# A change to a kernel

A Trainium2 kernel in raw Bass. Each change is traced through the code before it is run; then its result is given, and at the end why.

## The inputs

From the reference program:

~~~python
kernel_name = 'mk_flamingo_gated_d1_seqx_r2_c4f081'
~~~

The reference program's inputs, by name, type and shape:

~~~text
x: float32 [8, 100, 1024]
ctx_512: float32 [8, 722, 256]
g_xattn: float32 [1]
g_ffn: float32 [1]
L0_xattn_Wq: float32 [1024, 1024]
L0_xattn_Wkv_expand: float32 [2048, 256]
L0_xattn_Wout: float32 [1024, 1024]
L0_ffn_w1: float32 [4096, 1024]
L0_ffn_w2: float32 [1024, 4096]
~~~

## The kernel

This version passes the check below. Parts that the changes do not touch are left out, as marked.

~~~python
from contextlib import ExitStack
import concourse.bass as bass
from concourse import mybir
# ... lines 4 to 10 stand in the diff
P = 128
B, S, H = 8, 100, 1024
L = 256
HD = 64
F = 4096
N = B * S
HALF = N // 2
HB = B // 2
KC = H // P
LC = L // P
FC = F // P
LN_EPS = 1e-5
# ... lines 23 to 54 stand in the diff
        k_T = region_h[:, 2 * N:4 * N].rearrange("p (r t) -> p r t", r=2)
        v_rows = region_h[0:S, 4 * N:4 * N + 2 * B * P].rearrange("p (r b f) -> p r b f", r=2, b=B)
        xc_rows = region_h[0:S, 0:HB * H].rearrange("p (b f) -> p b f", b=HB)
        xi_rows = region_h[0:S, HB * H:HB * H + H].bitcast(I16).rearrange("p (r f) -> p r f", r=2)
# ... lines 59 to 61 left out
        NSM = 3
# ... lines 63 to 66 left out
        region_c = sb("region_c", [P, LC * N], F32)
        ctx_sb = region_c[:].rearrange("p (c t) -> p c t", c=LC)
# ... lines 69 to 78 left out
        diag = sb("diag", [S, 2, HALF], F32)
        ident = sb("ident", [P, P], F32)
        ident_b = sb("ident_b", [P, P], BF16)
        ones = sb("ones", [P, P], F32)
# ... lines 83 to 88 stand in the diff
        srcp = sb("srcp", [S, 2, HB], F32)
        gates = sb("gates", [P, 2], F32)
# ... lines 91 to 130 stand in the diff
            p, i = divmod(n, NTILE)
            return (0, 12, 22, 34)[p] + i // (PER, PER, PER, 2)[p]
        tiles_of = {}
# ... lines 134 to 136 left out
        LAST_SLOT = slot_of(NT - 1)
# ... lines 138 to 154 left out
                        10: [("root", 1)], 12: [("round", 4)], 13: [("round", 5)], 14: [("xq", 4)],
                        15: [("round", 6)], 16: [("xq", 5)], 17: [("round", 7)], 18: [("xq", 6)], 19: [("xq", 7)],
                        20: [("d", 1)]}
# ... lines 158 to 180 stand in the diff
                    sp.dma_start(stage[:, n % NSTAGE, :], (w1, w2)[p // 2][i]).then_inc(stage_in[n % NSTAGE], 16)
            for half in range(2):
                for o in range(KC):
                    u = KC * half + o
                    sp.wait_ge(y_added, u + 1)
                    sp.dma_start(out_t[o, :, half * HALF:(half + 1) * HALF], y_sb[:, u % 2, :])\
                        .then_inc(y_out[u % 2], 16)
            for r in range(2):
                sp.wait_ge(y_out[r], 16 * KC)
        @block.gpsimd
        def _(pool):
            pool.memset(ident[:], 0.0).then_inc(pool_own, 1)
            pool.memset(ident_b[:], 0.0).then_inc(pool_own, 1)
            pool.memset(mask[:], 0.0).then_inc(pool_own, 1)
            pool.memset(ones[:], 1.0).then_inc(consts_made, 1)
            pool.wait_ge(pool_own, 3)
            for m in (ident, ident_b):
                pool.affine_select(out=m[:], in_=m[:], compare_op=ALU.not_equal, fill=1.0, base=0,
                                   pattern=[[-1, P]], channel_multiplier=1).then_inc(consts_made, 1)
            pool.affine_select(out=mask[:], in_=mask[:], compare_op=ALU.is_ge, fill=NEG, base=0,
                               pattern=[[-1, S]], channel_multiplier=1).then_inc(consts_made, 1)
            def round_tile(n):
# ... lines 203 to 206 left out
                    pool.wait_ge(scale_done, p // 2 + 1)
                if t >= NWI:
# ... lines 209 to 214 stand in the diff
                    pool.wait_ge(max_done, s + 1)
                    nc.gpsimd.tensor_tensor(sm[:, r], sm[:, r], smax[:, s % 2, :].to_broadcast([S, HB, S]),
                                            ALU.subtract).then_inc(shifted, 1)
                tiles = [n for n in tiles_of.get(s, []) if n // NTILE % 2 == 1]
                for n in tiles[0:1]:
                    round_tile(n)
                if s < NGROUP:
# ... lines 222 to 227 stand in the diff
                pool.wait_ge(s_out, half + 1)
                for j in range(FC):
# ... lines 230 to 232 left out
                    nc.gpsimd.tensor_tensor(h, h, s_bc, ALU.mult).then_inc(h_mul, 1)
        @block.scalar
# ... lines 235 to 258 stand in the diff
                w = stage[:, n % NSTAGE, :]
# ... lines 260 to 272 stand in the diff
                    act.wait_ge(p_turned, g + 1)
                    if g >= 2:
                        act.wait_ge(pv_done, g - 1)
                    nc.scalar.copy(pT[:, g % 2, :], bank[5 + g % 2][0:S, 0:HALF]).then_inc(pT_out, 1)
# ... lines 277 to 289 stand in the diff
                        abs_tile(n)
            def centre(n):
                act.wait_ge(mean_done, n + 1)
                if n == 0:
                    act.wait_ge(pv_done, NGROUP)
                if n == HB:
                    act.wait_ge(xi_done, HB)
                for t in range(2):
                    ins = nc.scalar.activation(xc_rows[:, n % HB, t * 512:(t + 1) * 512],
                                               bank[3 + 2 * (n % 2) + t][0:S, :], ACT.Identity,
                                               bias=tiny[:, 7, n:n + 1])
                ins.then_inc(xc_done, 1)
            def ln2_root(half):
                act.wait_ge(ln2_var, half + 1)
                hs = slice(half * HB, (half + 1) * HB)
                root(tiny[:, 1, hs], tiny[:, 0, hs]).then_inc(ln2_sd, 1)
            def round_x(n):
# ... lines 307 to 309 left out
                nc.scalar.activation(xi_rows[:, n % 2, :], xc_rows[:, n % HB, :], ACT.Copy,
                                     scale=tiny[:, 5, n:n + 1]).then_inc(xi_done, 1)
            def copy_xq(n):
                act.wait_ge(xq_turned, n + 1)
                src = bank[7][:, 0:KC * S // 2].bitcast(BF16).rearrange("p (c t) -> p c t", c=KC)
                nc.scalar.copy(xq_T[:, :, n * S:(n + 1) * S], src).then_inc(xq_out, 1)
            def copy_d(half):
                act.wait_ge(d_done, half + 1)
                nc.scalar.copy(d_bc[:, half, :], bank[7][:, 0:HALF]).then_inc(d_out, 1)
            def gelu(half, j):
# ... lines 320 to 323 left out
                elif q == 0:
                    act.wait_ge(o_done, 2 * KC)
                nc.scalar.activation(h_ring[:, q % HSLOTS, :], bank[q % 3][:, 0:HALF], ACT.Gelu).then_inc(h_done, 1)
            def round_h(q):
# ... lines 328 to 332 left out
                nc.scalar.copy(hint[:, q % 2, :], h_ring[:, q % HSLOTS, :]).then_inc(h_int, 1)
            def copy_s(half):
# ... lines 335 to 340 left out
                nc.scalar.copy(e_bc[:, half, :], bank[4][:, 0:HALF]).then_inc(s_out, 1)
# ... lines 342 to 367 left out
        def _(dve):
            count = [0]
            def link(ins):
                count[0] += 1
                ins.then_inc(dve_own, 1)
                dve.wait_ge(dve_own, count[0])
            def masked_(ins):
                ins.then_inc(masked, 1)
                dve.wait_ge(masked, s + 1)
            def inv_root(hs):
                ve, sd, r, t = (tiny[:, i, hs] for i in range(4))
                link(nc.vector.reciprocal(r, sd))
                link(nc.vector.tensor_tensor(t, r, r, ALU.mult))
# ... lines 381 to 407 stand in the diff
                nc.vector.tensor_copy(v_rows[:, c % 2, half * HB:(half + 1) * HB, :],
                                      bank[u % 3][0:S, :].rearrange("p (b f) -> p b f", b=HB)).then_inc(v_out, 1)
            def clip_tile(n):
                p, i = divmod(n, NTILE)
                t = p // 2 * NTILE + i
                dve.wait_ge(w_int, t + 1)
                if t == 0:
                    dve.wait_ge(tr1_done, 2 * KC)
                if t == NTILE:
                    dve.wait_ge(proj_done, UNITS * KC)
                wq = (w1_q, w2_q)[p // 2]
                dst = wq[:, i] if p < 2 else wq[:, i // 4, i % 4 * KC:(i % 4 + 1) * KC]
                nc.vector.tensor_scalar(dst, wint[:, t % NWI, :].rearrange("p (k m) -> p k m", k=KC), 1.0, -1.0,
                                        ALU.min, ALU.max, saturate=False).then_inc(w_quant, 1)
            def sum_columns(w):
                dve.wait_ge(abs_done, NTILE * (w + 1))
                nc.vector.tensor_reduce(wtot[:, w, 0:1], wsum[:, w, :], AX.X, ALU.add).then_inc(sums_done, 1)
            def finish_scale(w):
                dve.wait_ge(tot_done, w + 1)
                link(nc.vector.tensor_scalar(wtot[:, w, 1:2], bank[7][:, 0:1], 1.0 / (F * H), Q_EPS,
                                             ALU.mult, ALU.max))
# ... lines 429 to 443 stand in the diff
                    dve.wait_ge(consts_made, 4)
                if s >= NSM:
                    dve.wait_ge(p_turned, s - NSM + 1)
                masked_(nc.vector.tensor_tensor(sm[:, r], bank[3 + s % 2][0:S, 0:HALF].rearrange("p (b k) -> p b k", b=HB),
                                             mask[:].unsqueeze(1).to_broadcast([S, HB, S]), ALU.add))
# ... lines 449 to 454 stand in the diff
                if s in SUM_SLOT:
                    sum_columns(SUM_SLOT[s])
                dve.wait_ge(exp_done, s + 1)
                link(nc.vector.tensor_reduce(ssum[:, s % 2, :], sm[:, r], AX.X, ALU.add))
                if s >= 2:
                    dve.wait_ge(normed, s - 1)
                nc.vector.reciprocal(srcp[:, s % 2, :], ssum[:, s % 2, :]).then_inc(rcp_done, 1)
            def gated_add(u):
                half, o = divmod(u, KC)
# ... lines 464 to 472 stand in the diff
                for t in range(2):
                    last = nc.vector.bn_stats(bn[:, n, t, :], bank[3 + 2 * (n % 2) + t][0:S, :])
                link(last)
                link(nc.vector.bn_aggr(mv[:, n, :], bn[:, n, :, :]))
                nc.vector.tensor_scalar(tiny[:, 7, n:n + 1], mv[:, n, 0:1], -1.0, None, ALU.mult).then_inc(mean_done, 1)
            def ln2_absmax(n):
                dve.wait_ge(xc_done, n + 1)
                link(nc.vector.tensor_reduce(tiny[:, 4, n:n + 1], xc_rows[:, n % HB, :], AX.X, ALU.max,
                                             apply_absolute_value=True))
            def ln2_var_step(half):
                hs = slice(half * HB, (half + 1) * HB)
                nc.vector.tensor_scalar(tiny[:, 0, hs], mv[:, hs, 1], LN_EPS, None, ALU.add).then_inc(ln2_var, 1)
            def ln2_scales(half):
                hs = slice(half * HB, (half + 1) * HB)
# ... lines 487 to 492 left out
                nc.vector.scalar_tensor_tensor(k, t, Q_MAX, r, ALU.mult, ALU.mult).then_inc(k_done, 1)
# ... lines 494 to 497 left out
            def spread(r, v):
                return nc.vector.tensor_tensor(diag[:, r, :].rearrange("p (b k) -> p b k", b=HB),
                                               ident[0:S, 0:S].unsqueeze(1).to_broadcast([S, HB, S]),
                                               v.to_broadcast([S, HB, S]), ALU.mult)
            def cast_x(n):
                dve.wait_ge(xi_done, n + 1)
# ... lines 504 to 514 stand in the diff
                        clip_tile(n)
                o = u - KC
                if 1 <= o <= 4:
                    ln2_stats(o - 1)
                if 2 <= o <= 5:
# ... lines 520 to 525 left out
                    cast_x(1)
                if o == 6:
                    cast_x(2)
                if o == 7:
                    cast_x(3)
            for s in (48, 49):
                for n in tiles_of[s]:
                    clip_tile(n)
            def scale_block(q):
                dve.wait_ge(f1_done, q + 1)
                if q % FC == 0:
                    dve.wait_ge(d_out, q // FC + 1)
                nc.vector.tensor_tensor(bank[q % 3][:, 0:HALF], bank[q % 3][:, 0:HALF], d_bc[:, q // FC, :], ALU.mult)\
                    .then_inc(f1_scaled, 1)
            def run_max(g):
# ... lines 541 to 543 left out
                if g % (FC // HG) == 0:
                    if g:
                        dve.wait_ge(run_turned, 1)
                    nc.vector.tensor_reduce(run, h, AX.X, ALU.max, apply_absolute_value=True).then_inc(run_done, 1)
# ... lines 548 to 551 left out
            def cast_h(q):
                dve.wait_ge(h_int, q + 1)
                half, j = divmod(q, FC)
                if q == 0:
                    dve.wait_ge(xq_turned, B)
# ... lines 557 to 588 left out
            for u in range(2 * KC):
# ... lines 590 to 601 left out
                dve.wait_ge(y_scaled, u + 1)
                nc.vector.tensor_tensor(y, y, x2_T[:, o, half * HALF:(half + 1) * HALF], ALU.add).then_inc(y_added, 1)
# ... lines 604 to 650 stand in the diff
                for b in range(HB):
                    t = slice((half * HB + b) * S, (half * HB + b + 1) * S)
                    last = nc.tensor.matmul(bank[3 + g % 2][0:S, b * S:(b + 1) * S], q_T[rows, c % 2, t],
                                            k_T[rows, c % 2, t], start=True, stop=True)
                last.then_inc(scores_done, 1)
            def turn_p(g):
# ... lines 657 to 659 left out
                for b in range(HB):
                    last = nc.tensor.transpose(bank[5 + g % 2][0:S, b * S:(b + 1) * S], sm[:, g % NSM, b, :],
                                               ident[0:S, 0:S])
                last.then_inc(p_turned, 1)
            def weigh_v(g):
                c, half, h = g // 4, g // 2 % 2, g % 2
# ... lines 666 to 672 stand in the diff
                    last = nc.tensor.matmul(bank[7][HD * h:HD * (h + 1), b * S:(b + 1) * S],
                                            v_rows[:, c % 2, half * HB + b, HD * h:HD * (h + 1)],
# ... lines 675 to 698 stand in the diff
                    pe.wait_ge((masked, pT_out)[n], NGROUP)
                else:
                    pe.wait_ge(xc_done, n - 1)
                for c in range(KC):
                    last = nc.tensor.transpose(bank[3 + 2 * (n % 2) + c // 4][0:S, c % 4 * P:(c % 4 + 1) * P],
                                               x2_T[:, c, n * S:(n + 1) * S], ident[:])
                last.then_inc(x2_turned, 1)
            def turn_xq(n):
# ... lines 707 to 714 left out
                for c in range(KC):
                    last = nc.tensor.transpose(out[:, c * S:(c + 1) * S], xb_rows[:, n % 2, c * P:(c + 1) * P],
                                               ident_b[0:S, 0:S])
                last.then_inc(xq_turned, 1)
# ... lines 719 to 723 left out
            def hidden(q):
                half, j = divmod(q, FC)
                if q < 3:
                    pe.wait_ge(x2_out, 2 * KC)
# ... lines 728 to 733 left out
                for k in range(KC):
                    last = nc.tensor.matmul(bank[q % 3][:, 0:HALF], w1_q[:, j, k, :],
                                            xq_T[:, k, half * HALF:(half + 1) * HALF],
                                            start=(k == 0), stop=(k == KC - 1))
                last.then_inc(f1_done, 1)
            def turn_run(half):
                pe.wait_ge(run_done, FC // HG * (half + 1))
                for b in range(HB):
                    last = nc.tensor.transpose(bank[3][0:S, b * P:(b + 1) * P], run[:, b * S:(b + 1) * S], ident[:])
                last.then_inc(run_turned, 1)
# ... lines 744 to 748 left out
            def output(u):
# ... lines 750 to 759 left out
                for k in range(FC):
                    last = nc.tensor.matmul(bank[q % 3][:, 0:HALF], w2_q[:, o, k, :], hq[half][:, k, :],
                                            start=(k == 0), stop=(k == FC - 1))
# ... lines 763 to 786 stand in the diff
                    turn_x2(o)
                if o in (6, 7):
# ... lines 789 to 803 left out
def kernel(x, ctx_512, g_xattn, g_ffn, L0_xattn_Wq, L0_xattn_Wkv_expand, L0_xattn_Wout, L0_ffn_w1, L0_ffn_w2):
# ... lines 805 to 807 left out
    def a(v):
        return np.asarray(v)
    x, ctxs = a(x), a(ctx_512)
    def tiles(w):
        o, i = w.shape
        return w.reshape(o // P, P, i // P, P).transpose(0, 3, 2, 1)
    wkv = a(L0_xattn_Wkv_expand)
    arrays = {
# ... lines 816 to 823 stand in the diff
        "g_ffn": np.broadcast_to(a(g_ffn).reshape(1, 1), (P, 1)),
    }
    arrays["w1"] = arrays["w1"].reshape(FC, P, H)
# ... lines 827 to 830 left out
    out = nc.dram_tensor("out_t", (KC, P, N), F32, kind="ExternalOutput").ap()
# ... lines 832 to 835 left out
~~~

## The check

Each version is built for the chip and then run in the instruction-level simulator with its race detector on. The run must end, and the outputs must be finite and agree with the reference within bounds. A version can fail by a data race, a semaphore race, a deadlock, NaN or inf, wrong values, a read of memory that it has not written, or a refusal by the build. The simulator fills memory that was never written with NaN and refuses most reads of bytes that still belong to an earlier tile.

## Change 1, to the kernel above

~~~diff
--- before.py
+++ after.py
@@ -4,7 +4,9 @@
 F32 = mybir.dt.float32
 BF16 = mybir.dt.bfloat16
 F8 = mybir.dt.float8e4
+F16 = mybir.dt.float16
 I16 = mybir.dt.int16
+I32 = mybir.dt.int32
 ALU = mybir.AluOpType
 ACT = mybir.ActivationFunctionType
 AX = mybir.AxisListType
@@ -23,32 +25,40 @@
 Q_EPS = 1e-5
 Q_MAX = 127.0
 NEG = -3.0e38
+TINY = 1e-30
+EXPONENT = 0x7F800000
+TOP = 2.0 ** 14
+XN_SCALE = 2.0 ** 10
 NSTAGE = 4
 NTILE = FC
 NWI = 3
+NJOB = 2 * KC
 HG = 4
 HSLOTS = FC + HG
 NGROUP = 4 * KC
-def flamingo_layer(nc, x_tok, x_t, ctx_t, wqkv, wout, w1, w2, g_attn, g_ffn, out_t):
+def flamingo_layer(nc, x_tok, x_t, ctx_t, wq, wkv, wv, wout, w1, w2, g_attn, g_ffn, out_t):
     with ExitStack() as ctx:
         def sb(name, shape, dt):
             return ctx.enter_context(nc.sbuf_tensor(name, shape, dt))
         def sem(name):
             return ctx.enter_context(nc.semaphore(name))
         region_x = sb("region_x", [P, KC * N], F32)
-        xn_T = region_x[:].rearrange("p (c t) -> p c t", c=KC)
-        x2_T = xn_T
+        xn_T = region_x[:].bitcast(F16).rearrange("p (s c t) -> p s c t", s=2, c=KC)
+        x2_T = region_x[:].rearrange("p (c t) -> p c t", c=KC)
         region_aw = sb("region_aw", [P, max(KC * N + KC * H, HSLOTS * HALF)], F32)
-        attn_T = region_aw[:, 0:KC * N].rearrange("p (c t) -> p c t", c=KC)
-        wout_sb = region_aw[:, KC * N:KC * N + KC * H].rearrange("p (o k m) -> p o k m", o=KC, k=KC)
+        attn_T = region_aw[:, 0:KC * N].bitcast(F16).rearrange("p (s c t) -> p s c t", s=2, c=KC)
+        wout_p = region_aw[:, KC * N:KC * N + KC * H].bitcast(F16).rearrange("p (s o f) -> p s o f", s=2, o=KC)
+        wv_all = region_aw[:, 0:LC * H]
         h_ring = region_aw[:, 0:HSLOTS * HALF].rearrange("p (s t) -> p s t", s=HSLOTS)
         region_w1 = sb("region_w1", [P, B * H], F32)
         x_rows = region_w1[0:S, :].rearrange("p (b f) -> p b f", b=B)
         w1_q = region_w1[:].bitcast(F8).rearrange("p (j k m) -> p j k m", j=FC, k=KC)
         hq_b = region_w1[:, 0:FC * HALF // 2].bitcast(BF16).rearrange("p (j t) -> p j t", j=FC)
         region_w2 = sb("region_w2", [P, B * H], F32)
-        QKV_COLS = (KC + 2 * LC) * P
-        wqkv_sb = region_w2[:, 0:2 * QKV_COLS].rearrange("p (r k m) -> p r k m", r=2, m=P)
+        wq_raw = region_w2[:, 0:2 * H].rearrange("p (r f) -> p r f", r=2)
+        wkv_sb = region_w2[:, 2 * H:3 * H].rearrange("p (r k m) -> p r k m", r=2, m=P)
+        wq_p = region_w2[:, 3 * H:5 * H].bitcast(F16).rearrange("p (r s f) -> p r s f", r=2, s=2)
+        wout_raw = region_w2[:, 5 * H:8 * H].rearrange("p (r f) -> p r f", r=3)
         w2_q = region_w2[:].bitcast(F8).rearrange("p (o k m) -> p o k m", o=KC, k=FC)
         region_h = sb("region_h", [P, FC * HALF // 2], F32)
         q_T = region_h[:, 0:2 * N].rearrange("p (r t) -> p r t", r=2)
@@ -83,6 +93,8 @@
         mask = sb("mask", [S, S], F32)
         bn = sb("bn", [S, B, 2, 6], F32)
         mv = sb("mv", [S, B, 2], F32)
+        sums = sb("sums", [S, 2, B], F32)
+        scratch = region_aw[0:S, LC * H:LC * H + H]
         tiny = sb("tiny", [S, 8, B], F32)
         smax = sb("smax", [S, 2, HB], F32)
         ssum = sb("ssum", [S, 2, HB], F32)
@@ -91,40 +103,52 @@
         gt = sb("gt", [P, 2], F32)
         wsum = sb("wsum", [P, 2, NTILE], F32)
         wtot = sb("wtot", [P, 2, 4], F32)
+        wm = sb("wm", [P, NJOB + 2], F32)
+        wg = sb("wg", [P, NJOB + 2], F32)
+        ws = sb("ws", [P, NJOB + 1], F32)
+        wi = sb("wi", [P, NJOB + 1], F32)
         bank = [ctx.enter_context(nc.psum_tensor(f"bank{i}", [P, 512], F32)) for i in range(8)]
         x_in = [sem(f"x_in{b}") for b in range(B)]
-        ctx_in, g_in, wout_in, xT_in = (sem(n) for n in ("ctx_in", "g_in", "wout_in", "xT_in"))
+        ctx_in, g_in, xT_in = (sem(n) for n in ("ctx_in", "g_in", "xT_in"))
         y_out = [sem(f"y_out{r}") for r in range(2)]
-        wqkv_in = [sem(f"wqkv_in{r}") for r in range(2)]
+        wq_in = [sem(f"wq_in{r}") for r in range(2)]
+        wkv_in = [sem(f"wkv_in{r}") for r in range(2)]
+        wout_in = [sem(f"wout_in{r}") for r in range(3)]
+        wm_done, wg_done, ws_done, w_hi, w_lo, attn_lo, xn_hi, xn_lo, ln1_act, wv_in, v_wm, v_wg, v_ws, act_own = (
+            sem(n) for n in ("wm_done", "wg_done", "ws_done", "w_hi", "w_lo", "attn_lo", "xn_hi", "xn_lo",
+                             "ln1_act", "wv_in", "v_wm", "v_wg", "v_ws", "act_own"))
         stage_in = [sem(f"stage_in{r}") for r in range(NSTAGE)]
-        (consts_made, dve_own, act_own, pool_own, ln1_var, ln1_sd, x_normed, tr1_done, xn_act, xn_dve,
+        (consts_made, dve_own, pool_own, ln1_var, ln1_sd, x_normed, tr1_done,
          proj_done, qk_out, v_out, scores_done, masked, max_done, shifted, exp_done, rcp_done, normed,
          p_turned, pT_out, pv_done, attn_out, abs_done, sums_done, tot_done, scale_done, w_int, w_quant,
          o_done, x2_out, x2_turned, mean_done, xc_done, ln2_var, ln2_sd, k_done, xi_done, xb_done, xq_turned,
          xq_out, d_diag, d_done, d_out, f1_done, f1_scaled, h_done, run_done, run_turned, se_diag, se_done,
          s_out, h_mul, h_int, hq_done, f2_done, y_scaled, y_added, gate_done) = (sem(n) for n in (
-            "consts_made", "dve_own", "act_own", "pool_own", "ln1_var", "ln1_sd", "x_normed", "tr1_done",
-            "xn_act", "xn_dve", "proj_done", "qk_out", "v_out", "scores_done", "masked", "max_done", "shifted",
+            "consts_made", "dve_own", "pool_own", "ln1_var", "ln1_sd", "x_normed", "tr1_done",
+            "proj_done", "qk_out", "v_out", "scores_done", "masked", "max_done", "shifted",
             "exp_done", "rcp_done", "normed", "p_turned", "pT_out", "pv_done", "attn_out", "abs_done",
             "sums_done", "tot_done", "scale_done", "w_int", "w_quant", "o_done", "x2_out", "x2_turned",
             "mean_done", "xc_done", "ln2_var", "ln2_sd", "k_done", "xi_done", "xb_done", "xq_turned", "xq_out",
             "d_diag", "d_done", "d_out", "f1_done", "f1_scaled", "h_done", "run_done", "run_turned", "se_diag",
             "se_done", "s_out", "h_mul", "h_int", "hq_done", "f2_done", "y_scaled", "y_added", "gate_done"))
         UNITS = 6
-        SLOT_UNITS = [(0,), (1,), (2, 3), (4, 5)]
+        SLOT_UNITS = [(0, 1), (2, 3), (4,), (5,)]
         def proj_bank_free(e, u):
             if u < 3:
-                if u == 0:
-                    e.wait_ge(xn_act, KC)
-                    e.wait_ge(xn_dve, KC)
                 return
             c, i = divmod(u - 3, UNITS)
-            if c >= KC:
-                e.wait_ge(x2_out, u - 3 - KC * UNITS + 1)
-            elif i < 4:
-                e.wait_ge(qk_out, 4 * c + i + 1)
+            if i in (2, 3):
+                e.wait_ge(v_out, 2 * c + i - 1)
             else:
-                e.wait_ge(v_out, 2 * c + i - 3)
+                e.wait_ge(qk_out, 4 * c + (i if i < 2 else i - 2) + 1)
+        job_slot = {4 * (c - 2): c for c in range(2, KC)} | {9 + 2 * o: KC + o for o in range(KC)}
+        ORDER = [0, 1] + [job_slot[t] for t in sorted(job_slot)]
+        AT = {job: n for n, job in enumerate(ORDER)}
+        def job_data(job):
+            if job < KC:
+                return wq_raw[:, job % 2], wq_p[:, job % 2], wq_in[job % 2], 16 * (job // 2 + 1)
+            o = job - KC
+            return wout_raw[:, o % 3], wout_p[:, :, o], wout_in[o % 3], 16 * (o // 3 + 1)
         NT = 4 * NTILE
         PER = 3
         def slot_of(n):
@@ -158,23 +182,40 @@
         block = ctx.enter_context(nc.Block())
         @block.sync
         def _(sp):
-            for b in range(HB):
+            def load_wq(c):
+                if c >= 2:
+                    sp.wait_ge(w_lo, AT[c - 2] + 1)
+                sp.dma_start(wq_raw[:, c % 2], wq[c]).then_inc(wq_in[c % 2], 16)
+            def load_wkv(c):
+                if c >= 2:
+                    sp.wait_ge(proj_done, UNITS * (c - 2) + 4)
+                sp.dma_start(wkv_sb[:, c % 2], wkv[c]).then_inc(wkv_in[c % 2], 16)
+            def load_wout(o):
+                if o >= 3:
+                    sp.wait_ge(w_lo, AT[KC + o - 3] + 1)
+                sp.dma_start(wout_raw[:, o % 3], wout[o]).then_inc(wout_in[o % 3], 16)
+            load_wkv(0)
+            sp.dma_start(ctx_sb[:], ctx_t).then_inc(ctx_in, 16)
+            for b in range(2):
                 sp.dma_start(x_rows[:, b, :], x_tok[b]).then_inc(x_in[b], 16)
-            sp.dma_start(ctx_sb[:], ctx_t).then_inc(ctx_in, 16)
-            sp.dma_start(wqkv_sb[:, 0], wqkv[0]).then_inc(wqkv_in[0], 16)
-            for b in range(HB, B):
+            load_wq(0)
+            for b in range(2, B):
                 sp.dma_start(x_rows[:, b, :], x_tok[b]).then_inc(x_in[b], 16)
-            sp.dma_start(wqkv_sb[:, 1], wqkv[1]).then_inc(wqkv_in[1], 16)
+            load_wq(1)
+            load_wkv(1)
+            sp.dma_start(wv_all, wv).then_inc(wv_in, 16)
             sp.dma_start(gates[:, 0:1], g_attn).then_inc(g_in, 16)
             sp.dma_start(gates[:, 1:2], g_ffn).then_inc(g_in, 16)
+            load_wq(2)
+            load_wq(3)
             for s in range(LAST_SLOT + 1):
-                if s % 4 == 0 and 2 <= s // 4 + 1 < KC:
-                    c = s // 4 + 1
-                    sp.wait_ge(proj_done, UNITS * (c - 1))
-                    sp.dma_start(wqkv_sb[:, c % 2], wqkv[c]).then_inc(wqkv_in[c % 2], 16)
-                if 12 <= s < 12 + KC:
-                    o = s - 12
-                    sp.dma_start(wout_sb[:, o], wout[o]).then_inc(wout_in, 16)
+                c, i = s // 4 + 2, s % 4
+                if i == 2 and c < KC:
+                    load_wkv(c)
+                if i == 3 and c + 2 < KC:
+                    load_wq(c + 2)
+                if s >= 6 and s % 2 == 0 and (s - 6) // 2 < KC:
+                    load_wout((s - 6) // 2)
                 for n in tiles_of.get(s, []):
                     p, i = divmod(n, NTILE)
                     stage_free(sp, n)
@@ -209,6 +250,16 @@
                     pool.wait_ge(w_quant, t - NWI + 1)
                 nc.gpsimd.tensor_scalar(wint[:, t % NWI, :], stage[:, n % NSTAGE, :], wtot[:, p // 2, 2:3], 0.0,
                                         ALU.mult, ALU.add).then_inc(w_int, 1)
+            def spread_max(job):
+                n = AT[job]
+                pool.wait_ge(wm_done, n + 1)
+                nc.gpsimd.partition_all_reduce(wg[:, job:job + 1], wm[:, job:job + 1], P,
+                                               bass.bass_isa.ReduceOp.max).then_inc(wg_done, 1)
+            spread_max(0)
+            spread_max(1)
+            pool.wait_ge(v_wm, 1)
+            nc.gpsimd.partition_all_reduce(wg[:, NJOB:NJOB + 2], wm[:, NJOB:NJOB + 2], P,
+                                           bass.bass_isa.ReduceOp.max).then_inc(v_wg, 1)
             for s in range(LAST_SLOT + 1):
                 if s < NGROUP:
                     r = s % NSM
@@ -222,6 +273,8 @@
                     pool.wait_ge(rcp_done, s + 1)
                     nc.gpsimd.tensor_tensor(sm[:, r], sm[:, r], srcp[:, s % 2, :].to_broadcast([S, HB, S]),
                                             ALU.mult).then_inc(normed, 1)
+                if s in job_slot:
+                    spread_max(job_slot[s])
                 for n in tiles[1:]:
                     round_tile(n)
             for half in range(2):
@@ -235,24 +288,44 @@
         def _(act):
             def root(dst, src):
                 return nc.scalar.activation(dst, src, ACT.Sqrt)
-            for half in range(2):
+            def ln1_sums(b):
+                act.wait_ge(x_in[b], 16)
+                if b > 1:
+                    act.wait_ge(ln1_act, b // 2)
+                nc.scalar.activation(scratch, x_rows[:, b, :], ACT.Copy, accum_out=sums[:, 0, b:b + 1])\
+                    .then_inc(act_own, 1)
+                act.wait_ge(act_own, b // 2 * 2 + 1)
+                nc.scalar.mul(tiny[:, 7, b:b + 1], sums[:, 0, b:b + 1], -1.0 / H).then_inc(act_own, 1)
+                act.wait_ge(act_own, b // 2 * 2 + 2)
+                nc.scalar.activation(scratch, x_rows[:, b, :], ACT.Square, bias=tiny[:, 7, b:b + 1],
+                                     accum_out=sums[:, 1, b:b + 1]).then_inc(ln1_act, 1)
+            def ln1_root(half):
                 act.wait_ge(ln1_var, half + 1)
                 root(tiny[:, 1, half * HB:(half + 1) * HB], tiny[:, 0, half * HB:(half + 1) * HB]).then_inc(ln1_sd, 1)
-            for half in range(2):
-                for c in range(0, KC, 2):
-                    act.wait_ge(tr1_done, half * KC + c + 1)
-                    nc.scalar.copy(xn_T[:, c, half * HALF:(half + 1) * HALF], bank[c][:, 0:HALF]).then_inc(xn_act, 1)
-            act.wait_ge(g_in, 32)
-            nc.scalar.activation(gt[:], gates[:], ACT.Tanh).then_inc(gate_done, 1)
+            def copy_xn(m):
+                half, c = divmod(m, KC)
+                act.wait_ge(tr1_done, m + 1)
+                nc.scalar.copy(xn_T[:, 0, c, half * HALF:(half + 1) * HALF], bank[3 + m % 5][:, 0:HALF])\
+                    .then_inc(xn_hi, 1)
+            def split_hi(job):
+                raw, pair, _, _ = job_data(job)
+                act.wait_ge(ws_done, AT[job] + 1)
+                if 2 <= job < KC:
+                    act.wait_ge(proj_done, UNITS * (job - 1))
+                nc.scalar.activation(pair[:, 0], raw, ACT.Copy, scale=ws[:, job:job + 1]).then_inc(w_hi, 1)
             def copy_unit(c, i):
                 u = UNITS * c + i
                 half = i % 2
                 act.wait_ge(proj_done, u + 1)
-                dst = (q_T, k_T)[i // 2]
                 if c >= 2:
                     act.wait_ge(scores_done, 4 * (c - 1))
-                nc.scalar.mul(dst[:, c % 2, half * HALF:(half + 1) * HALF], bank[u % 3][:, 0:HALF],
-                              (HD ** -0.5, 1.0)[i // 2]).then_inc(qk_out, 1)
+                t = slice(half * HALF, (half + 1) * HALF)
+                if i < 2:
+                    ins = nc.scalar.copy(k_T[:, c % 2, t], bank[u % 3][:, 0:HALF])
+                else:
+                    ins = nc.scalar.activation(q_T[:, c % 2, t], bank[u % 3][:, 0:HALF], ACT.Copy,
+                                               scale=wi[:, c:c + 1])
+                ins.then_inc(qk_out, 1)
             def abs_tile(n):
                 p, i = divmod(n, NTILE)
                 stage_wait(act, n)
@@ -260,13 +333,29 @@
                 if p // 2 * NTILE + i > 0:
                     act.wait_ge(abs_done, p // 2 * NTILE + i)
                 nc.scalar.activation(w, w, ACT.Abs, accum_out=wsum[:, p // 2, i:i + 1]).then_inc(abs_done, 1)
-            for i in range(4):
-                copy_unit(0, i)
+            ln1_sums(1)
+            copy_unit(0, 0)
+            copy_unit(0, 1)
+            ln1_sums(3)
+            ln1_root(0)
+            split_hi(0)
+            ln1_sums(5)
+            for m in range(KC):
+                copy_xn(m)
+            ln1_sums(7)
+            copy_unit(0, 4)
+            ln1_root(1)
+            for m in range(KC, 2 * KC):
+                copy_xn(m)
+            split_hi(1)
+            copy_unit(0, 5)
+            act.wait_ge(g_in, 32)
+            nc.scalar.activation(gt[:], gates[:], ACT.Tanh).then_inc(gate_done, 1)
             for s in range(LAST_SLOT + 1):
                 c = s // 4 + 1
                 if c < KC:
                     for i in SLOT_UNITS[s % 4]:
-                        if i < 4:
+                        if i not in (2, 3):
                             copy_unit(c, i)
                 if 1 <= s <= NGROUP:
                     g = s - 1
@@ -277,13 +366,17 @@
                 if 3 <= s <= NGROUP + 1 and s % 2 == 1:
                     q = (s - 3) // 2
                     act.wait_ge(pv_done, 2 * q + 2)
-                    nc.scalar.copy(attn_T[:, q // 2, (q % 2) * HALF:(q % 2 + 1) * HALF], bank[7][:, 0:HALF])\
-                        .then_inc(attn_out, 1)
+                    if q == 0:
+                        act.wait_ge(v_ws, 1)
+                    nc.scalar.activation(attn_T[:, 0, q // 2, (q % 2) * HALF:(q % 2 + 1) * HALF], bank[7][:, 0:HALF],
+                                         ACT.Copy, scale=ws[:, NJOB:NJOB + 1]).then_inc(attn_out, 1)
                 if s < NGROUP:
                     act.wait_ge(shifted, s + 1)
                     nc.scalar.activation(sm[:, s % NSM], sm[:, s % NSM], ACT.Exp).then_inc(exp_done, 1)
-                if s == 26:
-                    act.wait_ge(proj_done, UNITS * (KC - 1) + 2)
+                if s - 1 in job_slot:
+                    split_hi(job_slot[s - 1])
+                if s == 28:
+                    act.wait_ge(proj_done, UNITS * KC)
                     act.dma_start(x2_T, x_t).then_inc(xT_in, 16)
                 for n in tiles_of.get(s, []):
                     if n // NTILE % 2 == 0:
@@ -381,27 +474,76 @@
                 link(nc.vector.tensor_tensor(t, t, ve, ALU.mult))
                 link(nc.vector.tensor_scalar(t, t, -0.5, 1.5, ALU.mult, ALU.add))
                 link(nc.vector.tensor_tensor(r, r, t, ALU.mult))
-            for half in range(2):
+            def largest(job):
+                raw, _, arrived, value = job_data(job)
+                dve.wait_ge(arrived, value)
+                nc.vector.tensor_reduce(wm[:, job:job + 1], raw, AX.X, ALU.max, apply_absolute_value=True)\
+                    .then_inc(wm_done, 1)
+            def power_below(v):
+                link(nc.vector.tensor_scalar(v, v, TINY, None, ALU.max))
+                link(nc.vector.tensor_scalar(v.bitcast(I32), v.bitcast(I32), EXPONENT, None, ALU.bitwise_and))
+            def scale(job):
+                dve.wait_ge(wg_done, AT[job] + 1)
+                g = wg[:, job:job + 1]
+                power_below(g)
+                link(nc.vector.reciprocal(ws[:, job:job + 1], g))
+                if job < KC:
+                    nc.vector.tensor_scalar(wi[:, job:job + 1], g, HD ** -0.5 / (TOP * XN_SCALE), None, ALU.mult)
+                else:
+                    if job == KC:
+                        dve.wait_ge(gate_done, 1)
+                    link(nc.vector.tensor_scalar(wi[:, job:job + 1], g, 1.0 / TOP, wi[:, NJOB:NJOB + 1],
+                                                 ALU.mult, ALU.mult))
+                    nc.vector.tensor_tensor(wi[:, job:job + 1], wi[:, job:job + 1], gt[:, 0:1], ALU.mult)
+                nc.vector.tensor_scalar(ws[:, job:job + 1], ws[:, job:job + 1], TOP, None, ALU.mult).then_inc(ws_done, 1)
+            def split_lo(job):
+                raw, pair, _, _ = job_data(job)
+                dve.wait_ge(w_hi, AT[job] + 1)
+                nc.vector.scalar_tensor_tensor(pair[:, 1], raw, ws[:, job:job + 1], pair[:, 0],
+                                               ALU.mult, ALU.subtract).then_inc(w_lo, 1)
+            def v_magnitudes():
+                dve.wait_ge(ctx_in, 16)
+                dve.wait_ge(wv_in, 16)
+                nc.vector.tensor_reduce(wm[:, NJOB:NJOB + 1], region_c[:], AX.X, ALU.max, apply_absolute_value=True)
+                nc.vector.tensor_reduce(wm[:, NJOB + 1:NJOB + 2], wv_all, AX.X, ALU.max, apply_absolute_value=True)\
+                    .then_inc(v_wm, 1)
+            def attn_scale():
+                dve.wait_ge(v_wg, 1)
+                g = wg[:, NJOB:NJOB + 1]
+                link(nc.vector.scalar_tensor_tensor(g, g, float(L), wg[:, NJOB + 1:NJOB + 2], ALU.mult, ALU.mult))
+                power_below(g)
+                link(nc.vector.reciprocal(ws[:, NJOB:NJOB + 1], g))
+                nc.vector.tensor_scalar(wi[:, NJOB:NJOB + 1], g, 1.0 / TOP, None, ALU.mult)
+                nc.vector.tensor_scalar(ws[:, NJOB:NJOB + 1], ws[:, NJOB:NJOB + 1], TOP, None, ALU.mult)\
+                    .then_inc(v_ws, 1)
+            def ln1_stats(b):
+                dve.wait_ge(x_in[b], 16)
+                for t in range(2):
+                    last = nc.vector.bn_stats(bn[:, b, t, :], x_rows[:, b, t * 512:(t + 1) * 512])
+                link(last)
+                link(nc.vector.bn_aggr(mv[:, b, :], bn[:, b, :, :]))
+            def ln1_norm(half):
                 hs = slice(half * HB, (half + 1) * HB)
-                for b in range(half * HB, (half + 1) * HB):
-                    dve.wait_ge(x_in[b], 16)
-                    for t in range(2):
-                        last = nc.vector.bn_stats(bn[:, b, t, :], x_rows[:, b, t * 512:(t + 1) * 512])
-                    link(last)
-                    link(nc.vector.bn_aggr(mv[:, b, :], bn[:, b, :, :]))
-                nc.vector.tensor_scalar(tiny[:, 0, hs], mv[:, hs, 1], LN_EPS, None, ALU.add).then_inc(ln1_var, 1)
+                even, odd = (slice(half * HB + i, (half + 1) * HB, 2) for i in range(2))
+                nc.vector.tensor_scalar(tiny[:, 7, even], mv[:, even, 0], -1.0, None, ALU.mult)
+                nc.vector.tensor_scalar(tiny[:, 0, even], mv[:, even, 1], LN_EPS, None, ALU.add)
+                dve.wait_ge(ln1_act, HB // 2 * (half + 1))
+                nc.vector.tensor_scalar(tiny[:, 0, odd], sums[:, 1, odd], 1.0 / H, LN_EPS, ALU.mult, ALU.add)\
+                    .then_inc(ln1_var, 1)
                 dve.wait_ge(ln1_sd, half + 1)
                 inv_root(hs)
+                link(nc.vector.tensor_scalar(tiny[:, 2, hs], tiny[:, 2, hs], XN_SCALE, None, ALU.mult))
                 for b in range(half * HB, (half + 1) * HB):
-                    nc.vector.tensor_scalar(x_rows[:, b, :], x_rows[:, b, :], mv[:, b, 0:1], tiny[:, 2, b:b + 1],
-                                            ALU.subtract, ALU.mult).then_inc(x_normed, 1)
-            for half in range(2):
-                for c in range(1, KC, 2):
-                    dve.wait_ge(tr1_done, half * KC + c + 1)
-                    nc.vector.tensor_copy(xn_T[:, c, half * HALF:(half + 1) * HALF], bank[c][:, 0:HALF])\
-                        .then_inc(xn_dve, 1)
+                    nc.vector.tensor_scalar(x_rows[:, b, :], x_rows[:, b, :], tiny[:, 7, b:b + 1], tiny[:, 2, b:b + 1],
+                                            ALU.add, ALU.mult).then_inc(x_normed, 1)
+            def xn_low(m):
+                half, c = divmod(m, KC)
+                t = slice(half * HALF, (half + 1) * HALF)
+                dve.wait_ge(xn_hi, m + 1)
+                nc.vector.tensor_tensor(xn_T[:, 1, c, t], bank[3 + m % 5][:, 0:HALF], xn_T[:, 0, c, t], ALU.subtract)\
+                    .then_inc(xn_lo, 1)
             def copy_v(c, half):
-                u = UNITS * c + 4 + half
+                u = UNITS * c + 2 + half
                 dve.wait_ge(proj_done, u + 1)
                 if c >= 2:
                     dve.wait_ge(pv_done, 4 * (c - 1))
@@ -429,15 +571,40 @@
                 link(nc.vector.reciprocal(wtot[:, w, 2:3], wtot[:, w, 1:2]))
                 nc.vector.tensor_scalar(wtot[:, w, 3:4], wtot[:, w, 1:2], 1.0 / Q_MAX, None, ALU.mult)\
                     .then_inc(scale_done, 1)
-            for half in range(2):
-                copy_v(0, half)
+            ln1_stats(0)
+            largest(0)
+            ln1_stats(2)
+            ln1_norm(0)
+            scale(0)
+            copy_v(0, 0)
+            copy_v(0, 1)
+            ln1_stats(4)
+            split_lo(0)
+            for m in range(KC):
+                xn_low(m)
+            ln1_stats(6)
+            ln1_norm(1)
+            largest(1)
+            for m in range(KC, 2 * KC):
+                xn_low(m)
+            scale(1)
+            v_magnitudes()
+            split_lo(1)
+            attn_scale()
+            def attn_low(q):
+                dve.wait_ge(attn_out, q + 1)
+                c, t = q // 2, slice(q % 2 * HALF, (q % 2 + 1) * HALF)
+                nc.vector.scalar_tensor_tensor(attn_T[:, 1, c, t], bank[7][:, 0:HALF], ws[:, NJOB:NJOB + 1],
+                                               attn_T[:, 0, c, t], ALU.mult, ALU.subtract).then_inc(attn_lo, 1)
             for s in range(NGROUP):
                 c = s // 4 + 1
+                if s % 4 == 1 and c < KC:
+                    for half in range(2):
+                        copy_v(c, half)
+                if s >= 4 and s % 2 == 0:
+                    attn_low((s - 4) // 2)
                 if SUM_SLOT.get(s - 1) is not None:
                     finish_scale(SUM_SLOT[s - 1])
-                if s % 4 == 3 and c < KC:
-                    for half in range(2):
-                        copy_v(c, half)
                 r = s % NSM
                 dve.wait_ge(scores_done, s + 1)
                 if s == 0:
@@ -449,6 +616,12 @@
                 if s >= 2:
                     dve.wait_ge(shifted, s - 1)
                 nc.vector.tensor_reduce(smax[:, s % 2, :], sm[:, r], AX.X, ALU.max).then_inc(max_done, 1)
+                if s in job_slot:
+                    largest(job_slot[s])
+                if s - 1 in job_slot:
+                    scale(job_slot[s - 1])
+                if s - 2 in job_slot:
+                    split_lo(job_slot[s - 2])
                 for n in tiles_of.get(s - 1, []):
                     if n // NTILE % 2 == 1:
                         clip_tile(n)
@@ -464,9 +637,9 @@
                 dve.wait_ge(o_done, u + 1)
                 if u == 0:
                     dve.wait_ge(xT_in, 16)
-                    dve.wait_ge(gate_done, 1)
                 x2 = x2_T[:, o, half * HALF:(half + 1) * HALF]
-                nc.vector.scalar_tensor_tensor(x2, bank[u % 3][:, 0:HALF], gt[:, 0:1], x2, ALU.mult, ALU.add)\
+                nc.vector.scalar_tensor_tensor(x2, bank[u % 3][:, 0:HALF], wi[:, KC + o:KC + o + 1], x2,
+                                               ALU.mult, ALU.add)\
                     .then_inc(x2_out, 1)
             def ln2_stats(n):
                 dve.wait_ge(x2_turned, n + 1)
@@ -504,11 +677,14 @@
                 if n >= 2:
                     dve.wait_ge(xq_turned, n - 1)
                 nc.vector.tensor_copy(xb_rows[:, n % 2, :], xi_rows[:, n % 2, :]).then_inc(xb_done, 1)
+            attn_low(2 * KC - 2)
             for u in range(2 * KC):
+                if u == 3:
+                    attn_low(2 * KC - 1)
                 gated_add(u)
-                if u == 0:
+                if u == 3:
                     sum_columns(1)
-                if u == 1:
+                if u == 4:
                     finish_scale(1)
                 if u >= 2:
                     for n in tiles_of[34 + u - 2]:
@@ -604,47 +780,56 @@
         @block.tensor
         def _(pe):
             pe.wait_ge(consts_made, 4)
-            for half in range(2):
+            def turn_x(half):
                 pe.wait_ge(x_normed, HB * (half + 1))
                 for c in range(KC):
-                    if half:
-                        pe.wait_ge((xn_act, xn_dve)[c % 2], c // 2 + 1)
+                    m = half * KC + c
+                    if m >= 5:
+                        pe.wait_ge(xn_lo, m - 4)
                     for b in range(HB):
-                        last = nc.tensor.transpose(bank[c][:, b * S:(b + 1) * S],
+                        last = nc.tensor.transpose(bank[3 + m % 5][:, b * S:(b + 1) * S],
                                                    x_rows[:, half * HB + b, c * P:(c + 1) * P], ident[0:S, 0:S])
                     last.then_inc(tr1_done, 1)
-            def half_of(v, half):
-                return v[..., half * HALF:(half + 1) * HALF]
+            def split_product(out, w, x, ks, first, final):
+                for k in ks:
+                    wk = [w[:, p, k * P:(k + 1) * P] for p in range(2)]
+                    xk = [x[:, p, k] for p in range(2)]
+                    for n, (a, b) in enumerate(((0, 0), (0, 1), (1, 0))):
+                        last = nc.tensor.matmul(out, wk[a], xk[b], start=(k == first and n == 0),
+                                                stop=(k == final and n == 2))
+                return last
             def project(c, i):
                 u = UNITS * c + i
                 half = i % 2
                 proj_bank_free(pe, u)
+                w = wkv_sb[:, c % 2]
+                t = slice(half * HALF, (half + 1) * HALF)
                 if i == 0:
-                    pe.wait_ge(wqkv_in[c % 2], 16 * (c // 2 + 1))
-                if u == 2:
-                    pe.wait_ge(ctx_in, 16)
-                w = wqkv_sb[:, c % 2]
+                    pe.wait_ge(wkv_in[c % 2], 16 * (c // 2 + 1))
+                    if c == 0:
+                        pe.wait_ge(ctx_in, 16)
                 if i < 2:
-                    for k in range(KC):
-                        last = nc.tensor.matmul(bank[u % 3][:, 0:HALF], w[:, k, :],
-                                                xn_T[:, k, half * HALF:(half + 1) * HALF],
-                                                start=(k == 0), stop=(k == KC - 1))
+                    for k in range(LC):
+                        last = nc.tensor.matmul(bank[u % 3][:, 0:HALF], w[:, k, :], ctx_sb[:, k, t],
+                                                start=(k == 0), stop=(k == LC - 1))
                 elif i < 4:
-                    for k in range(LC):
-                        last = nc.tensor.matmul(bank[u % 3][:, 0:HALF], w[:, KC + k, :],
-                                                ctx_sb[:, k, half * HALF:(half + 1) * HALF],
-                                                start=(k == 0), stop=(k == LC - 1))
-                else:
                     for b in range(HB):
                         n = half * HB + b
                         for k in range(LC):
                             last = nc.tensor.matmul(bank[u % 3][0:S, b * P:(b + 1) * P],
-                                                    ctx_sb[:, k, n * S:(n + 1) * S], w[:, KC + LC + k, :],
+                                                    ctx_sb[:, k, n * S:(n + 1) * S], w[:, LC + k, :],
                                                     start=(k == 0), stop=(k == LC - 1))
+                else:
+                    pe.wait_ge(w_lo, AT[c] + 1)
+                    if c == 0:
+                        pe.wait_ge(xn_lo, KC * (half + 1))
+                    last = split_product(bank[u % 3][:, 0:HALF], wq_p[:, c % 2], xn_T[:, :, :, t], range(KC), 0, KC - 1)
                 last.then_inc(proj_done, 1)
             def scores(g):
                 c, half, h = g // 4, g // 2 % 2, g % 2
                 pe.wait_ge(qk_out, 4 * c + 3 + half)
+                if g == 0:
+                    pe.wait_ge(xn_lo, 2 * KC)
                 if g >= 2:
                     pe.wait_ge(masked, g - 1)
                 rows = slice(HD * h, HD * (h + 1))
@@ -666,7 +851,7 @@
                 pe.wait_ge(pT_out, g + 1)
                 pe.wait_ge(v_out, 2 * c + half + 1)
                 if h == 0 and g:
-                    pe.wait_ge(attn_out, g // 2)
+                    pe.wait_ge(attn_lo, g // 2)
                 if g - 10 in (0,):
                     pe.wait_ge(scale_done, 1)
                 for b in range(HB):
@@ -675,24 +860,23 @@
                                             pT[:, g % 2, b * S:(b + 1) * S], start=True, stop=True)
                 last.then_inc(pv_done, 1)
             def total(w, groups):
-                pe.wait_ge(attn_out, groups)
+                pe.wait_ge(attn_lo, groups)
                 pe.wait_ge(sums_done, w + 1)
                 nc.tensor.matmul(bank[7][:, 0:1], ones[:], wtot[:, w, 0:1], start=True, stop=True).then_inc(tot_done, 1)
-            def out_proj(u):
+            def out_proj(u, ks=range(KC)):
                 half, o = divmod(u, KC)
-                pe.wait_ge(attn_out, 2 * KC - 1 + half)
-                if u == 0:
-                    pe.wait_ge(wout_in, 16 * KC)
-                if u < 3:
-                    pe.wait_ge(v_out, 2 * KC)
-                    pe.wait_ge(qk_out, 4 * KC)
-                else:
-                    pe.wait_ge(x2_out, u - 2)
-                for k in range(KC):
-                    last = nc.tensor.matmul(bank[u % 3][:, 0:HALF], wout_sb[:, o, k, :],
-                                            attn_T[:, k, half * HALF:(half + 1) * HALF],
-                                            start=(k == 0), stop=(k == KC - 1))
-                last.then_inc(o_done, 1)
+                if 0 in ks:
+                    pe.wait_ge(w_lo, NJOB)
+                    if u < 3:
+                        pe.wait_ge(v_out, 2 * KC)
+                        pe.wait_ge(qk_out, 4 * KC)
+                    else:
+                        pe.wait_ge(x2_out, u - 2)
+                pe.wait_ge(attn_lo, 2 * ks[-1] + 1 + half)
+                last = split_product(bank[u % 3][:, 0:HALF], wout_p[:, :, o],
+                                     attn_T[:, :, :, half * HALF:(half + 1) * HALF], ks, 0, KC - 1)
+                if KC - 1 in ks:
+                    last.then_inc(o_done, 1)
             def turn_x2(n):
                 pe.wait_ge(x2_out, KC * (n // HB + 1))
                 if n < 2:
@@ -763,24 +947,35 @@
                     if u == 1 and k == KC:
                         spread_se(1)
                 last.then_inc(f2_done, 1)
-            for i in range(UNITS):
+            for i in range(4):
                 project(0, i)
+            turn_x(0)
+            project(0, 4)
+            turn_x(1)
+            project(0, 5)
             for s in range(NGROUP + 2):
                 c = s // 4 + 1
                 if c < KC:
                     for i in SLOT_UNITS[s % 4]:
                         project(c, i)
+                if 28 <= s < 31:
+                    out_proj(s - 28, range(KC - 1))
                 if s < NGROUP:
                     scores(s)
-                else:
-                    out_proj(s - NGROUP)
+                if s == NGROUP:
+                    out_proj(0, range(KC - 1, KC))
                 if 1 <= s <= NGROUP:
                     turn_p(s - 1)
+                if s == NGROUP:
+                    out_proj(1, range(KC - 1, KC))
+                    out_proj(2, range(KC - 1, KC))
                 if s >= 2:
                     weigh_v(s - 2)
+                if s == NGROUP:
+                    out_proj(3)
                 if s in SUM_SLOT:
                     total(SUM_SLOT[s], (s - 1) // 2)
-            for u in range(2, 2 * KC):
+            for u in range(4, 2 * KC):
                 out_proj(u)
                 o = u - KC
                 if 0 <= o < HB:
@@ -816,8 +1011,10 @@
         "x_tok": x,
         "x_t": x.reshape(N, KC, P).transpose(2, 1, 0),
         "ctx_t": ctxs[:, :S].reshape(N, LC, P).transpose(2, 1, 0),
-        "wqkv": np.concatenate([tiles(a(L0_xattn_Wq)), tiles(wkv[:H]), tiles(wkv[H:])], axis=2),
-        "wout": tiles(a(L0_xattn_Wout)),
+        "wq": tiles(a(L0_xattn_Wq)).reshape(KC, P, H),
+        "wkv": np.concatenate([tiles(wkv[:H]), tiles(wkv[H:])], axis=2),
+        "wv": tiles(wkv[H:]).transpose(1, 0, 2, 3).reshape(P, LC * H),
+        "wout": tiles(a(L0_xattn_Wout)).reshape(KC, P, H),
         "w1": tiles(a(L0_ffn_w1)),
         "w2": tiles(a(L0_ffn_w2)).reshape(KC, P, 4, KC * P).transpose(0, 2, 1, 3),
         "g_attn": np.broadcast_to(a(g_xattn).reshape(1, 1), (P, 1)),
~~~

### Trace

1. The diff, in order.
- Constants and dtypes: adds `F16`, `I32`, `TINY`, `EXPONENT`, `TOP`, `XN_SCALE` and `NJOB` = 16.
- Regions: `xn_T`, `attn_T` and `wout_p` become fp16 pairs. `wv_all` and `scratch` sit in `region_aw`; `wq_raw`, `wkv_sb`, `wq_p` and `wout_raw` in `region_w2`.
- Small tiles: `sums`, `wm`, `wg`, `ws`, `wi`, plus new semaphores. `act_own` moves to another list.
- `SLOT_UNITS` and `proj_bank_free` follow a new unit order (k, k, v, v, q, q). `job_slot`, `ORDER` and `AT` are new.
- SP: loads split per weight. Pool: `spread_max`. ACT: LN1 sums, `copy_xn`, `split_hi`, scaled attention copy, x2 load at slot 28.
- DVE: `largest`, `scale`, `split_lo`, `attn_low`. In the tail, `sum_columns(1)` moves from u=0 to u=3 and `finish_scale(1)` from u=1 to u=4.
- PE: `turn_x` on banks 3-7, `split_product`, and `out_proj` in parts from slot 28, with a tail from u=4.
- Host arrays: split and reshaped.

2. Views. `region_x` has 6400 words, so 12800 halves = 2·8·800. `attn_T` uses words 0-6399 and `wout_p` 6400-14591, which is 16384 halves = 2·8·1024. `region_w2` holds 2048 + 1024 + 2048 + 3072 = 8192 words. All of them fit. The added tiles take a few hundred bytes per partition.

3. Does attention overwrite `wv_all` (words 0-2047) or `scratch` (2048-3071) too early? The first attention copy waits `v_ws`, incremented in `attn_scale` after `v_magnitudes` read `wv_all` and Pool answered with `v_wg`. `scratch` is used only by ACT. Its last Square increments `ln1_act` to 4, which DVE waits for in `ln1_norm(1)`, well before `v_ws`. Both overlaps are ordered.

4. LN1 on ACT, b=1: the copy gives `act_own` 1 and is waited, the mul gives 2 and is waited, then Square gives `ln1_act` 1. b=3 waits `ln1_act` 1 and then `act_own` 3 and 4. `ln1_norm(0)` waits 2. The counts agree. DVE writes the even columns of `tiny[:, 7]` and ACT the odd ones, all before the links in `inv_root`.

5. Is the prologue free of a cycle? PE projects units 0-3. Unit 3 waits `qk_out` 1, given by `copy_unit(0, 0)`. DVE gets `ln1_act` 2 after ACT's `ln1_sums(3)`. `scale(0)` gives `ws_done` 1, `split_hi(0)` gives `w_hi` 1, `split_lo(0)` gives `w_lo` 1. `turn_x(0)` at m=5 reuses bank 3 after `xn_lo` 1. `project(0, 4)` waits `xn_lo` 8, then ACT takes `ln1_root(1)` and DVE continues `ln1_norm(1)`. `turn_x(1)` starts with m=8 on bank 6 after `xn_lo` 4. Each wait has an earlier producer.

6. Bank reuse with the new order: u=3 and 4 wait `qk_out` 1 and 2, u=5 and 6 wait `v_out` 1 and 2, u=7 and 8 wait `qk_out` 3 and 4. ACT copies units 0, 1, 4, 5 in that order and DVE copies 2, 3. The formula matches.

7. Range: the scale is 2^14 over the power of two at or below the maximum, so a scaled weight stays under 2^15. LN1 output is at most 32, times 1024 gives 32768, inside fp16. In raw-bit mode the Trainium skill's page on DVE scalar operands says an immediate is a raw 32-bit pattern, so the exponent mask suits the hardware. How the builder encodes the Python integer is not shown.

8. Middle trip, first weight total: `weigh_v(10)` waits `scale_done` 1, which points to a sum slot of 11. `total` there waits `attn_lo` 5. DVE in slot 12 runs `attn_low(4)` before `finish_scale`, and ACT gave `attn_out` 5 in slot 11. That order holds.

9. Slot 28 on PE: `out_proj(0, range(7))` waits `w_lo` 16, `v_out` 16, `qk_out` 32 and `attn_lo` 13. Job 15 has slot 23, so `split_lo` runs in DVE slot 25. `attn_low(12)` opens DVE slot 28 with `attn_out` 13 from ACT slot 27. `copy_unit(7, 5)` is in ACT slot 27. All of these are reachable. The x2 load waits `proj_done` 48, the last reader of `xn_T`.

10. Slots 32 and 33 on PE: `out_proj(0)` to `out_proj(2)` finish with `attn_lo` 15, from DVE's `attn_low(14)`. `out_proj(3)` waits `x2_out` 1 and gives `o_done` 4. DVE can therefore complete `gated_add(0)`, `gated_add(1)` and `gated_add(2)`. No cycle yet.

11. Does the later scale still precede its consumers? The DVE tail body begins, in order: `if u == 3: attn_low(2 * KC - 1)`; `gated_add(u)`; `if u == 3: sum_columns(1)`; `if u == 4: finish_scale(1)`; and the unchanged `if u >= 2: for n in tiles_of[34 + u - 2]: clip_tile(n)`. At u=2 this clips the tiles of slot 34. `slot_of` gives `34 + i // 2` for p=3, so these are n=96 and 97, with i=0 and 1.

12. `clip_tile(96)`: p=3, t = 1·32 + 0 = 32, so `dve.wait_ge(w_int, 33)`. `w_int` is incremented only by Pool's `round_tile`, once per tile. The p=1 tiles supply 32 increments, and the 33rd is tile 96 itself. `round_tile(96)` contains `pool.wait_ge(scale_done, p // 2 + 1)`, that is `scale_done` 2, and scales by `wtot[:, 1, 2:3]`. The guard above that wait is left out, but it has to cover the first tile of the second weight for the scale to be ordered at all.

13. Who gives `scale_done` 2? Only `finish_scale(1)`, whose last instruction increments it. Its only tail call is now at u=4 on DVE, behind the u=2 clip. Could a loop call supply it? In the slot loop `finish_scale` is called for `SUM_SLOT.get(s - 1)`, whose table is left out. The kept tail calls show weight 1 is handled in the tail, and its absolute sums cover p=2 tiles in slots 22 to 33, past DVE's last slot 31. No earlier source fits.

14. The cycle: DVE at u=2 waits for `w_int` 33. Pool waits for `scale_done` 2. That needs DVE at u=3 (`sum_columns(1)`), then PE's total, then DVE at u=4. DVE executes its stream in order and cannot pass the wait. The old code finished the scale at u=1, one trip before the first such clip. Without the wait on Pool, tile 96 would read an unwritten scale, but the printed wait stands.

15. Beyond it: PE's second total needs `attn_lo` 16 and `sums_done` 2, both only from u=3, so PE stops as well. `partition_all_reduce` writes separate columns, each waited through `wg_done` or `v_wg`.

16. Weighing: the prologue, bank rotation and overlays close. The postponed `finish_scale(1)` against the unmoved clip at u=2 blocks on every schedule. The remaining uncertainties are the builder's treatment of the integer mask and the Pool reduction. The expected first failure is a hang in the output-projection tail.

Verdict before the run: it deadlocks (chance of passing: 4 in 100).

### Result

The version deadlocked.

~~~text
DeadlockException: Deadlock detected!
simulate(): machine quiescent with 5 timeline(s) still parked — deadlock:
  Core 0: DVE waits for PL, PL waits for DVE.
  Core 0: DVE is stuck at I-2736 (EventSemaphore, just before kernel.py:562): w_int (Sem163) is 32 and must be >= 33. PL I-666 (TensorScalarPtr, kernel.py:251) would add 1, but comes 1 instruction after I-665, where PL is stuck; 31 more instructions would add to it.
  Core 0: PL is stuck at I-665 (EventSemaphore, just before kernel.py:251): scale_done (Sem162) is 1 and must be >= 2. DVE I-2757 (TensorScalarPtr, kernel.py:572) would add 1, but comes 11 instructions after I-2736, where DVE is stuck.
  Core 0: PE is stuck at I-4844 (EventSemaphore, just before kernel.py:865): attn_lo (Sem125) is 15 and must be >= 16. DVE I-2741 (TensorScalarPtr, kernel.py:597) would add 1, but comes 3 instructions after I-2736, where DVE is stuck.
  Core 0: ACT is stuck at I-1468 (EventSemaphore, just before kernel.py:391): mean_done (Sem168) is 0 and must be >= 1. DVE I-2798 (TensorScalarPtr, kernel.py:650) would add 1, but comes 32 instructions after I-2736, where DVE is stuck; 7 more instructions would add to it.
  Core 0: SP is stuck at I-302 (DMACopy, kernel.py:222): w_int (Sem163) is 32 and must be >= 33. PL I-666 (TensorScalarPtr, kernel.py:251) would add 1, but comes 1 instruction after I-665, where PL is stuck; 31 more instructions would add to it.
~~~

## Trying a fix

Step 14's cycle: DVE, clipping tile 96, lacks `w_int` 33 (has 32); PL lacks `scale_done` 2 (has 1), 11 DVE instructions later. PE's `attn_lo` 16 is equally trapped. `attn_low(2 * KC - 1)`, `sum_columns(1)` and `finish_scale(1)` must precede that clip, yet follow `gated_add(0)`, which releases `out_proj(3)`.

~~~diff
--- before.py
+++ after.py
@@ -680,10 +680,10 @@
             attn_low(2 * KC - 2)
             for u in range(2 * KC):
-                if u == 3:
+                if u == 1:
                     attn_low(2 * KC - 1)
                 gated_add(u)
-                if u == 3:
+                if u == 1:
                     sum_columns(1)
-                if u == 4:
+                if u == 2:
                     finish_scale(1)
                 if u >= 2:
~~~

`gated_add(0)` lets PE pass `out_proj(3)` and weigh group 31, so `attn_out` 16 arrives. At u=1 DVE gives `attn_lo` 16 and `sums_done` 2; PE's total then lets DVE give `scale_done` 2 at u=2, before clipping tile 96. Bank 7 keeps its order: low half read, total written, total read. The untested remainder is the quantised feed-forward part, whose rounding may expose an error in the fp16 splits or the integer mask. Chance of passing: 83 in 100.

The patched version passed the check.

The patched version passed in the simulator; it was not run on a chip. The patch cures the cycle and keeps the fp16 splits and the split `out_proj`. It gives up most of the postponement: `attn_low(2 * KC - 1)` and `sum_columns(1)` move forward from u=3 to u=1, `finish_scale(1)` from u=4 to u=2. The try's "yet follow `gated_add(0)`" is false for `sum_columns(1)`, which waits only `abs_done`. No run separated the three moved calls. The try also rests on the left-out `SUM_SLOT` table for the place of PE's second total.

## Why change 1 failed

The deciding rule, shown by the code and the message, is that a wait blocks everything behind it in its engine's stream, even the instruction that would let another engine satisfy it. Before the change, the scale was finished at u=1, one trip before the first clip that needed it. A chip would likely hang too (not run). The Trainium skill's page "Debugging Trainium Hangs" lists unsatisfiable semaphore waits as a cause.

The trace in hindsight. The forecast before the run was right, by the real cause; steps 11 to 14 decided it.

Step 13 is false in "p=2 tiles in slots 22 to 33": `22 + i // 3` with i=31 gives 32, so the slots are 22 to 32. That is still past DVE's last slot, 31, and the conclusion stands.

Steps 8 and 13 rested on the `SUM_SLOT` table, and step 12 on the guard in `round_tile`, all left out. The message settles the guard for tile 96 and shows PE held for the last `attn_lo`, as step 15 said. The pass of the patched version settles the doubts about the integer mask and the Pool reduction for the simulator only.

To carry over. When a change moves the producer of a scale later in an engine's unrolled loop, find the first trip on which that same engine waits for work another engine does with that scale, and check that the producer comes before it.
